# A change to a kernel

A Trainium2 kernel in raw Bass. Each change is traced through the code before it is run; then its result is given, and at the end why.

## The inputs

From the reference program:

~~~python
kernel_name = 'mk_recurrent_d2_jaxref_r8_5f2796'
~~~

The reference program's inputs, by name, type and shape:

~~~text
L0_attn_x: float32 [8, 512, 128]
L0_attn_down_w: float32 [128, 64]
L0_attn_down_b: float32 [64]
L0_attn_up_w: float32 [64, 128]
L0_attn_up_b: float32 [128]
L0_attn_norm1_w: float32 [64]
L0_attn_norm2_w: float32 [128]
L0_attn_qkv1_w: float32 [32, 96]
L0_attn_qkv1_b: float32 [96]
L0_attn_proj1_w: float32 [32, 32]
L0_attn_proj1_b: float32 [32]
L0_attn_rpb1: float32 [19, 8]
L0_attn_qkv2_w: float32 [32, 96]
L0_attn_qkv2_b: float32 [96]
L0_attn_proj2_w: float32 [32, 32]
L0_attn_proj2_b: float32 [32]
L0_attn_rpb2: float32 [39, 8]
L0_attn_ffn_w1: float32 [128, 256]
L0_attn_ffn_b1: float32 [256]
L0_attn_ffn_w2: float32 [256, 128]
L0_attn_ffn_b2: float32 [128]
L0_ffn_gate_w: float32 [8, 128]
L0_ffn_gate_b: float32 [8]
L0_ffn_w1: float32 [8, 256, 128]
L0_ffn_b1: float32 [8, 256]
L0_ffn_w3: float32 [8, 256, 128]
L0_ffn_b3: float32 [8, 256]
L0_ffn_w2: float32 [8, 128, 128]
L0_ffn_b2: float32 [8, 128]
L0_ffn_sw1: float32 [256, 128]
L0_ffn_sb1: float32 [256]
L0_ffn_sw3: float32 [256, 128]
L0_ffn_sb3: float32 [256]
L0_ffn_sw2: float32 [128, 128]
L0_ffn_sb2: float32 [128]
L1_attn_wq: float32 [128, 128]
L1_attn_wk: float32 [128, 128]
L1_attn_wv: float32 [128, 128]
L1_attn_wo: float32 [128, 128]
L1_attn_pope_bias: float32 [16, 8]
L1_ffn_ln_weight: float32 [128]
L1_ffn_router_w: float32 [128, 8]
L1_ffn_w1: float32 [8, 128, 352]
L1_ffn_w3: float32 [8, 128, 352]
L1_ffn_w2: float32 [8, 352, 128]
~~~

## The kernel

This version passes the check below. Parts that the changes do not touch are left out, as marked.

~~~python
from contextlib import ExitStack
import numpy as np
import concourse.bass as bass
from concourse import mybir
F32 = mybir.dt.float32
F32R = mybir.dt.float32r
I32 = mybir.dt.int32
ALU = mybir.AluOpType
ACT = mybir.ActivationFunctionType
AX = mybir.AxisListType
B, T, D = 8, 512, 128
NT = T // 128
TILES = B * NT
E = 8
WIN = (10, 20)
# ... lines 16 to 27 left out
BLK = 512
NBLK = (2 * B * T + E * (BLK - 1)) // BLK
SLOTS = NBLK * BLK
# ... lines 31 to 34 left out
FF = 352
FCH = [(0, 128), (128, 128), (256, 96)]
NCH = len(FCH)
PARTS = NBLK * NCH
V_W = H1 * (HD1 + 1) + 32 - (HD1 + 1)
SROWS = 48
UNITS = 2 * B
STEPS = 32
TAIL_AT = {1: 0, 3: 1, 5: 2, 7: 3, 9: 4, 11: 5, 13: 6}
PASS_AT = (2, 6, 12, 16)
LEAD = 20
def plan0():
# ... lines 47 to 56 left out
    for b in range(B + 1):
        for n in range(FRONT):
# ... lines 59 to 68 left out
            if b < B and n == 9:
                out.append(("split", b))
    while passed < PASSES + 3:
        out.append(("pass", passed))
# ... lines 73 to 138 stand in the diff
        if what == "norm":
            uses.append(("xnt", a[0]))
        elif what == "route":
            uses.append(("prefix",))
# ... lines 143 to 146 left out
    return {use: n for n, use in enumerate(uses)}
def turns1(plan):
    uses = []
    for what, *a in plan:
        if what == "norm":
# ... lines 152 to 173 stand in the diff
        "logits down gpair lpair y qkv S aux_full xit_tp "
        "logits1 h0_full h1_full ms st pv y1",
    "ScalarE":
        "init_a lexp qkv_sb wexp0 wexp1 h3g h3l th yev sqs0 xit split_hi gth "
        "lexp1 xrh sexp soft ex oe y1ev gth1",
    "GpSimd":
        "rstd rstd_xi rstd0 pstep wsub1 wpv1 rstd1 emb_k sl init_p",
    "VectorE":
        "init_v stats xn xi_raw xi_sq xi prod S_sb wmax0 wmax1 wsub0 wsum0 wsum1 wpv0 wout0 wout1 "
        "lsub hot eb pos gw gused lused gg lc a x1 h0 s_done split_lo gsum x0 step "
        "stats1 xn1 h lsub1 hot1 eb1 pos1 gw1 emb_q hi lo mx m2 fused ot gsum1 out",
    "the last reader of a shared bank":
        "aux_free h0_free h1_free",
# ... lines 187 to 193 stand in the diff
    with ctx:
        sem = {n: ctx.enter_context(nc.semaphore(n)) for n in " ".join(SIGNALS.values()).split()}
        def sb(name, shape, dt=F32, where=ctx):
            return where.enter_context(nc.sbuf_tensor(name, shape, dt))
        XS0D = nc.dram_tensor("XS0D", (SLOTS, D), F32, kind="Internal").ap()
        XS1D = nc.dram_tensor("XS1D", (SLOTS, D), F32, kind="Internal").ap()
        Y0D = nc.dram_tensor("Y0D", (SLOTS, D), F32, kind="Internal").ap()
        Y1D = nc.dram_tensor("Y1D", (SLOTS, D), F32, kind="Internal").ap()
        W1SD = nc.dram_tensor("W1SD", (E, 128, 4 * FF), F32, kind="Internal").ap()
        blocks = lambda d: d.rearrange("(j p t) d -> j p t d", p=128, t=NT)
        X = sb("X", [128, TILES, 128])
        XN = sb("XN", [128, TILES, 128])
        XNT = sb("XNT", [128, B, T])
        IDENT = sb("IDENT", [128, 128])
        ONES = sb("ONES", [128, 128])
# ... lines 209 to 212 left out
        LNW = sb("LNW", [128, 1])
        ROUTW = sb("ROUTW", [128, E])
        WATT = sb("WATT", [128, 6, 128])
        TRIG = sb("TRIG", [128, 4, T])
# ... lines 217 to 231 left out
        with ExitStack() as one:
# ... lines 233 to 244 left out
            ROWS = sb0("ROWS", [1, 3, 128])
            ALROW = sb0("ALROW", [1, 128])
            RPB = [sb0(f"RPB{r}", [128, 2 * WIN[r] - 1]) for r in range(2)]
            BIAS = [sb0(f"BIAS{r}", [128, WIN[r], WIN[r]]) for r in range(2)]
# ... lines 249 to 255 left out
            WB = sb0("WB", [128, 4, WB_W])
# ... lines 257 to 288 left out
        KS = sb1("KS", [128, 3, 4, T], F32R)
        V = sb1("V", [128, 2, NT, V_W])
        MAG = sb1("MAG", [128, 4, T])
        EH = sb1("EH", [128, 4, T])
# ... lines 293 to 299 left out
        A4 = sb1("A4", [128, 3, T])
        YE1 = sb1("YE1", [128, 2, NT, 128])
        XS1 = sb1("XS1", [128, 2, NT, 128])
        W2 = sb1("W2", [128, 2, NCH, 128])
# ... lines 304 to 307 left out
        XRH = sb1("XRH", [128, 2, T], F32R)
        XRL = sb1("XRL", [128, 2, T], F32R)
        WH = sb1("WH", [128, 2, 4, FF], F32R)
        TH1 = sb1("TH1", [128, 2, T])
        SL = sb1("SL", [128, 2, T])
        YGF = A4[:, 0:2, :].rearrange("p k (t d) -> p k t d", t=NT)
        PS = ctx.enter_context(nc.psum_tensor("PS", [128, 8, 512], F32))
        first, second = plan0(), plan1()
        AUX, SHARED = turns0(first), turns1(second)
# ... lines 317 to 320 left out
        def bc(ap, shape, axis):
            return ap.unsqueeze(axis).to_broadcast(shape)
# ... lines 323 to 325 left out
        def bank_filled(eng, *use):
            n = SHARED[use]
            eng.wait_ge(sem[f"h{n % 2}_full"], n // 2 + 1)
            return PS[:, 5 + n % 2, :], sem[f"h{n % 2}_free"]
        def layer0_over(eng):
            eng.wait_ge(sem["s_done"], B)
            eng.wait_ge(sem["yev"], PASSES)
# ... lines 333 to 338 left out
        def _(sp):
            x_t = A["x"].rearrange("(g p) d -> p g d", p=128)
            y_t = A["y"].rearrange("(b t p) d -> b p t d", b=B, t=NT)
            def load(dst, src, name):
                sp.dma_start(dst, src).then_inc(sem[name], 16)
# ... lines 344 to 367 left out
            sp.wait_ge(sem["init_p"], 1)
# ... lines 369 to 382 left out
            def passing(k):
                j = k - B + 2
                if 0 <= j < NBLK:
                    if j == 0:
                        sp.wait_ge(sem["eb"], 1)
                    if j >= 4:
                        sp.wait_ge(sem["y"], B + j - 4 + 1)
# ... lines 390 to 392 left out
                    if j == 0:
                        sp.wait_ge(sem["sent"], 16 * 2 * TILES)
                    if j >= 2:
                        sp.wait_ge(sem["aux_full"], AUX["xs", B + j - 2] + 1)
                    load(XS[:, j % 2], blocks(XS0D)[j], f"xs{j % 2}")
                j = k - B - 3
                if 0 <= j < NBLK:
                    sp.wait_ge(sem["yev"], B + j + 1)
                    load(blocks(Y0D)[j], YE[:, j % 2], f"sto{j % 2}")
            def split(e):
                sp.wait_ge(sem["split_lo"], e + 1)
# ... lines 404 to 411 left out
                elif what == "split":
                    split(*a)
# ... lines 414 to 421 stand in the diff
                    sp.wait_ge(sem[part], b + 1)
                    for dst, at, low in ((QS, 0, (0, 0, 1)), (KS, 2, (0, 1, 0))):
                        for r in range(3):
                            for par in range(2):
                                row = 64 * par + 16 * r
# ... lines 427 to 429 left out
            def turn(u):
                for part in range(2):
                    sp.wait_ge(sem["m2"], 2 * u + part + 1)
                    for par in range(2):
                        row = 64 * par + SROWS + part
                        at = 32 * (u % 2) + 4 * par
                        load(QS[row:row + 1, u % 3].bitcast(F32), M2[at:at + 4, part, :], f"mst{u % 3}")
            def weights(j):
                e = sp.value_load(EB[1][0:1, j:j + 1], min_val=0, max_val=E - 1)
                load(WH[:, j % 2].rearrange("p s f -> p (s f)").bitcast(F32),
# ... lines 440 to 473 stand in the diff
            sp.wait_ge(sem["stored"], 16 * B)
        @block.tensor
        def _(pe):
            def signal(ins, name):
                ins.then_inc(sem[name], 1)
# ... lines 479 to 488 left out
            def turned(out, src):
                for t in range(NT):
                    ins = pe.transpose(out[:, 128 * t:128 * t + 128], src[:, t, :], IDENT[:])
                return ins
# ... lines 493 to 496 left out
            def norm(b):
# ... lines 498 to 500 left out
            def down(b):
                pe.wait_ge(sem["aux_free"], AUX["xnt", b] + 1)
                signal(tok_matmul(tiles(LG[0], b), XNT[:, b], GATEW[:]), "logits")
# ... lines 504 to 526 left out
                        pe.wait_ge(sem["prod"], NCHUNK * b + c + 1)
# ... lines 528 to 533 left out
            def tail(b, k):
                if k == 0:
                    bank = aux("proj", b)
# ... lines 537 to 566 left out
            def passing(k):
                if k < PASSES:
# ... lines 569 to 575 left out
                    for pair, (used, full) in enumerate((("gused", "gpair"), ("lused", "lpair"))):
                        if k:
                            pe.wait_ge(sem[used], k)
                        for m in range(2):
                            at = 128 * (2 * pair + m)
                            ins = pe.matmul(PS[:, 2 * pair + m, :], w[:, at:at + 128], x, start=True, stop=True)
                        signal(ins, full)
                if B <= k + 1 < PASSES:
                    j = k + 1 - B
                    out = aux("xs", k + 1)
                    pe.wait_ge(sem[f"xs{j % 2}"], 16 * (j // 2 + 1))
                    signal(turned(out, XS[:, j % 2]), "aux_full")
                p = k - 2
                if 0 <= p < PASSES:
                    pe.wait_ge(sem["a"], p + 1)
                    if p:
                        pe.wait_ge(sem["yev"], p)
                    else:
                        pe.wait_ge(sem["lsub"], 1)
                    w, row = (WS0, ROWS[:, 2]) if p < B else (WB[:, (p - B) % 4], B2R[:, (p - B) % 4])
# ... lines 596 to 620 left out
            def bank(*use):
                n = SHARED[use]
                if n >= 2:
                    pe.wait_ge(sem[f"h{n % 2}_free"], n // 2)
                return PS[:, 5 + n % 2, :], f"h{n % 2}_full"
            def norm1(b):
                out, full = bank("xnt", b)
                pe.wait_ge(sem["xn1"], b + 1)
                signal(turned(out, X1N[:, b % 2]), full)
            def logits1(b):
# ... lines 631 to 641 stand in the diff
            def row_max(u, i):
                s = STEPS * u + i
                hp, t, par = i // 8, i // 2 % 4, i % 2
                if i == 0:
                    pe.wait_ge(sem[f"stk{u % 3}"], 16 * 12 * (u // 3 + 1))
# ... lines 647 to 651 left out
            def turn(u):
                out, full = bank("turn", u)
                pe.wait_ge(sem["mx"], STEPS * (u + 1))
# ... lines 655 to 657 left out
            def attend(m):
                u, n = divmod(m, 8)
                g, k = divmod(n, NT)
                pe.wait_ge(sem["ex"], 4 * m + 4)
                if n == 0:
                    filled = SHARED["v", u // 2]
                    pe.wait_ge(sem[f"h{filled % 2}_free"], filled // 2 + 1)
                if k == 0 and m:
                    pe.wait_ge(sem["oe"], 2 * u + g)
                for a in range(4):
                    at = (8 * (u % 2) + 4 * g + a) * (HD1 + 1)
                    ins = pe.matmul(PS[32 * a:32 * a + 32, 4, :], V[:, u // 2 % 2, k, at:at + 32], P[:, m % 2, a, :],
                                    start=k == 0, stop=k == NT - 1)
                signal(ins, "pv")
            def scores(u, i):
                n, half = divmod(i, 2)
                g, k = divmod(n, NT)
# ... lines 675 to 680 stand in the diff
                        pe.wait_ge(sem["ex"], s - 1)
                    rows = slice(64 * (a % 2), 64 * (a % 2) + SROWS + 2)
# ... lines 683 to 732 stand in the diff
                elif what == "logits":
                    logits1(*a)
                elif what == "route":
                    out, full = bank("prefix")
# ... lines 737 to 743 left out
                    row_max(*a)
                elif what == "turn":
# ... lines 746 to 753 stand in the diff
                    out, full = bank("ott", a[0])
                    pe.wait_ge(sem["ot"], 4 * a[0] + 4)
                    signal(turned(out, OT), full)
                elif what == "wo":
                    out, full = bank("wo", a[0])
# ... lines 759 to 766 stand in the diff
                act.activation(*a, **k).then_inc(sem[name], 1)
            def norm(b):
                go("aux_free", XNT[:, b], aux_filled(act, "xnt", b), ACT.Copy)
# ... lines 770 to 789 left out
            def tail(b, k):
# ... lines 791 to 799 left out
                if k in (4, 5):
                    c = k - 4
                    go("aux_free", GL[:, c, :], aux_filled(act, ("ffn1a", "ffn1b")[c], b), ACT.Gelu,
                       bias=FB1[:, c:c + 1])
            def passing(k):
                if k < PASSES:
                    bias = WS0[:, 512:516] if k < B else WB[:, (k - B) % 4, 512:516]
                    for s, (pair, used, done) in enumerate((("gpair", "gused", "h3g"), ("lpair", "lused", "h3l"))):
                        act.wait_ge(sem[pair], k + 1)
                        if k:
                            act.wait_ge(sem[used], k)
# ... lines 811 to 832 left out
            for what, *a in first:
# ... lines 834 to 848 left out
                elif what == "pass":
                    passing(*a)
# ... lines 851 to 875 stand in the diff
                    act.wait_ge(sem["init_p"], 4)
                if b >= 2:
                    act.wait_ge(sem["pv"], 16 * (b - 1))
                heads = V[:, b % 2, :, 0:H1 * (HD1 + 1)].rearrange("p t (h d) -> p t h d", h=H1)
                act.activation(heads[:, :, :, 0:HD1], src.rearrange("p (t h d) -> p t h d", t=NT, h=H1),
                               ACT.Copy).then_inc(free, 1)
            def scores(u, i):
                n, half = divmod(i, 2)
                m = 8 * u + n
                for a in range(2 * half, 2 * half + 2):
                    s = 4 * m + a
                    act.wait_ge(sem["st"], s + 1)
# ... lines 888 to 915 stand in the diff
                    act.wait_ge(sem["gsum"], b + 1)
                    if b:
                        act.wait_ge(sem["x0"], b)
                    go("gth", OTT[:], XNT[:, b], ACT.Tanh, scale=0.5)
                elif what == "norm":
                    src, free = bank_filled(act, "xnt", a[0])
                    act.activation(XNT[:, a[0]], src, ACT.Copy).then_inc(free, 1)
# ... lines 923 to 934 stand in the diff
                    grp = a[0]
                    act.wait_ge(sem["pv"], 4 * grp + 4)
                    if grp >= 2:
# ... lines 938 to 951 stand in the diff
                    if b:
                        act.wait_ge(sem["out"], b)
                    go("gth1", TH1[:, 0, :], A4[:, 2, :], ACT.Tanh, scale=0.5)
        @block.gpsimd
        def _(pool):
            done = {}
            def go(name, ins):
                done[name] = done.get(name, 0) + 1
                ins.then_inc(sem[name], 1)
                pool.wait_ge(sem[name], done[name])
            def rsqrt(dst, src, scale, eps, name):
                go("pstep", pool.tensor_scalar(VAR[:], src, scale, eps, ALU.mult, ALU.add))
# ... lines 964 to 989 left out
            for what, *a in first:
                if what == "stats":
                    b = a[0]
                    pool.wait_ge(sem["stats"], b + 1)
# ... lines 994 to 1010 left out
                elif what == "tail" and a[1] == 2:
                    pool.wait_ge(sem["sqs0"], a[0] + 1)
# ... lines 1013 to 1020 stand in the diff
                var = tiles(MV, b)[:, :, 1]
                for n, (k, c) in enumerate(((1.0, eps), (1.0 + eps, eps * eps))):
                    go("pstep", pool.tensor_scalar(VAR[:], var, k, c, ALU.mult, ALU.add))
# ... lines 1024 to 1030 left out
            for what, *a in second:
# ... lines 1032 to 1038 left out
                elif what == "route":
                    pool.wait_ge(sem["pos1"], 2)
                elif what == "send":
                    g = a[0]
                    for k in range(2):
# ... lines 1044 to 1065 stand in the diff
                        for n in range(2):
                            pool.wait_ge(sem[f"sto1_{n}"], 16 * len(range(n, NBLK, 2)))
                        pool.wait_ge(sem["y1"], PARTS)
# ... lines 1069 to 1072 left out
        def _(dve):
            count = [0]
            def go(name, ins):
                ins.then_inc(sem[name], 1)
            def step(ins):
                count[0] += 1
                ins.then_inc(sem["step"], 1)
                dve.wait_ge(sem["step"], count[0])
# ... lines 1081 to 1098 left out
            def route(L, RT, scale):
                s3 = [128, TILES, E]
                pre = ("", "1")[L]
                dve.wait_ge(sem["logits" + pre], B)
# ... lines 1103 to 1125 left out
                if L:
                    ps, free = bank_filled(dve, "prefix")
                    freed = SHARED["prefix",] // 2 + 1
                else:
                    ps, free = aux_filled(dve, "prefix"), sem["aux_free"]
# ... lines 1131 to 1166 left out
            def combine(b, yg, gw, dst, first_adds, name):
                for k in range(2):
                    for t in range(NT):
# ... lines 1170 to 1173 left out
                        else:
                            ins = dve.scalar_tensor_tensor(dst[:, t], yg[:, k, t], w, dst[:, t], ALU.mult, ALU.add)
# ... lines 1176 to 1224 left out
                        go("prod", dve.tensor_tensor(dst, bc(q, full, 3), bc(kk, full, 2), ALU.mult))
# ... lines 1226 to 1276 left out
                    dve.wait_ge(sem["th"], e + 1)
# ... lines 1278 to 1304 left out
            for what, *a in first:
# ... lines 1306 to 1312 left out
                elif what == "down":
# ... lines 1314 to 1316 left out
                    dve.wait_ge(sem["down"], b + 1)
                    go("xi_raw", dve.tensor_tensor(tiles(XIR, b), ntok(PS[:, 4 + b % 2, 0:256]),
                                                   bc(DOWNB[:], [128, NT, 64], 1), ALU.add))
                elif what == "route":
# ... lines 1321 to 1324 left out
                    dve.wait_ge(sem["init_p"], 3)
# ... lines 1326 to 1329 left out
                elif what == "pass":
                    passing(*a)
# ... lines 1332 to 1361 stand in the diff
                step(dve.scalar_tensor_tensor(g, g, 0.5, s, ALU.mult, ALU.mult))
                go("x0" if done == "gth" else "out", dve.tensor_tensor(tiles(X, b), tiles(X, b), g, ALU.add))
            for what, *a in second:
                if what == "sum":
# ... lines 1366 to 1373 left out
                elif what == "norm":
                    b = a[0]
                    dve.wait_ge(sem["rstd1"], 2 * b + 1)
                    if b >= 2:
                        n = SHARED["xnt", b - 2]
                        dve.wait_ge(sem[f"h{n % 2}_full"], n // 2 + 1)
# ... lines 1380 to 1389 left out
                elif what == "hilo":
                    b = a[0]
                    dve.wait_ge(sem["emb_q"], b + 1)
                    dve.wait_ge(sem["emb_k"], b + 1)
# ... lines 1394 to 1396 left out
                elif what == "max":
                    u, i = a
                    s = STEPS * u + i
                    hp, t, par = i // 8, i // 2 % 4, i % 2
                    dve.wait_ge(sem["ms"], s + 1)
                    if i == 0 and u >= 2:
                        n = SHARED["turn", u - 2]
# ... lines 1404 to 1410 stand in the diff
                        dve.wait_ge(sem[f"mst{(u - 2) % 3}"], 16 * 4 * ((u - 2) // 3 + 1))
                    m2 = M2[32 * (u % 2):32 * (u % 2) + 8]
                    go("m2", dve.tensor_scalar(m2[:, 0, :].bitcast(F32R), src[0:8], -1.0, None, ALU.mult))
                    dve.wait_ge(sem["m2"], 2 * u + 1)
                    dve.scalar_tensor_tensor(m2[:, 1, :].bitcast(F32R), src[0:8], -1.0, m2[:, 0, :],
                                             ALU.mult, ALU.subtract).then_inc(free, 1)
# ... lines 1417 to 1423 stand in the diff
                    den = DEN[:, grp % 2, :].rearrange("p (t a) -> p t a", t=NT)
                    if grp % 4 == 0 and grp:
                        n = SHARED["ott", grp // 4 - 1]
                        dve.wait_ge(sem[f"h{n % 2}_full"], n // 2 + 1)
                    step(dve.reciprocal(den, o[:, :, :, HD1]))
                    dst = OT[:].rearrange("p t (h d) -> p t h d", h=H1)[:, :, 4 * (grp % 4):4 * (grp % 4) + 4]
                    dve.tensor_tensor(dst, o[:, :, :, 0:HD1], bc(den, [128, NT, 4, HD1], 3), ALU.mult).then_inc(free, 1)
# ... lines 1431 to 1438 stand in the diff
                    if b:
                        dve.wait_ge(sem["out"], b)
                    n = SHARED["wo", b]
                    dve.wait_ge(sem[f"h{n % 2}_free"], n // 2 + 1)
# ... lines 1443 to 1445 left out
def kernel(**inputs):
# ... lines 1447 to 1475 left out
    count = np.concatenate([BLK * np.arange(E), np.arange(NBLK)]).astype(np.float32)
    arrays = {
# ... lines 1478 to 1480 left out
        "count": np.tile(count, (128, 1)),
# ... lines 1482 to 1499 left out
    ins, aps = {}, {}
# ... lines 1501 to 1507 left out
~~~

## The check

Each version is built for the chip and then run in the instruction-level simulator with its race detector on. The run must end, and the outputs must be finite and agree with the reference within bounds. A version can fail by a data race, a semaphore race, a deadlock, NaN or inf, wrong values, a read of memory that it has not written, or a refusal by the build. The simulator fills memory that was never written with NaN and refuses most reads of bytes that still belong to an earlier tile.

## Change 1, to the kernel above

~~~diff
--- before.py
+++ after.py
@@ -73,66 +73,92 @@
         passed += 1
     return out
 def plan1():
-    slots = [[] for _ in range(LEAD + 16 * UNITS + 14)]
+    count = LEAD + 16 * UNITS + 16
+    early, late = [[] for _ in range(count)], [[] for _ in range(count)]
     def put(slot, *item):
-        slots[slot].append(item)
+        early[slot].append(item)
+    def after(slot, *item):
+        late[slot].append(item)
     def chain(at, b):
-        put(at, "sum", b)
-        put(at, "get", b + 2) if b + 2 < B else None
-        put(at + 1, "mix", b)
-        put(at + 1, "stats", b)
-        put(at + 2, "norm", b)
-        put(at + 3, "logits", b)
+        after(at, "sum", b)
+        after(at + 1, "mix", b)
+        after(at + 1, "stats", b)
+        if b + 1 < B:
+            after(at + 1, "get", b + 1)
+        after(at + 2, "norm", b)
+        after(at + 3, "logits", b)
     def embed(at, b):
-        put(at, "qk", b, 1)
-        put(at + 1, "qk", b, 0)
-        put(at + 3, "mag", b, 1)
-        put(at + 4, "mag", b, 0)
-        put(at + 6, "hilo", b)
+        for n, par in enumerate((2, 3, 0, 1)):
+            put(at + n, "qk", b, par)
+            put(at + n + 1, "qkev", b, par)
+        put(at + 5, "exp", b)
+        put(at + 6, "ln", b)
+        put(at + 8, "mag", b)
+        put(at + 9, "hilo", b)
     for b in range(1, B):
-        chain(0 if b == 1 else 6 + 6 * (b - 2) + 6, b)
-    put(48, "route")
+        chain(1 if b == 1 else 8 + 6 * (b - 1), b)
+    put(54, "route")
     for g in range(TILES):
-        put(50 + g, "send", g)
-    embed(4, 1)
-    put(11, "stack", 2)
-    put(4, "v", 1)
+        put(56 + g, "send", g)
+    embed(6, 1)
+    put(5, "v", 1)
+    put(6, "vev", 1)
+    put(16, "stack", 2)
     for b in range(2, B):
         embed(32 * b - 21, b)
         put(32 * b - 8, "v", b)
+        put(32 * b - 7, "vev", b)
     for u in range(3, UNITS):
-        put(LEAD + 16 * (u - 2), "stack", u)
+        put(LEAD + 16 * (u - 2) + 2, "stack", u)
     for u in range(UNITS):
         put(16 * u + 16, "turn", u)
+        after(16 * u + 16, "minus", u)
         for g in range(2):
             at = LEAD + 16 * u + 10 + 8 * g
             put(at, "oe", 2 * u + g)
-            put(at + 1, "oq", 2 * u + g)
+            after(at, "oq", 2 * u + g)
+            after(at + 1, "ot", 2 * u + g)
             if u % 2 and g:
-                put(at + 3, "out", u // 2)
+                after(at + 2, "out", u // 2)
+                after(at + 3, "outev", u // 2)
                 put(at + 4, "wo", u // 2)
-    for n in range(PARTS + 5):
-        put(86 + 2 * n, "ff", n - 2)
+                put(at + 5, "woev", u // 2)
+    start = 92
+    for j in range(NBLK):
+        at = start + 2 * (NCH * j) - 2
+        put(at - 2 if j else at, "load", j)
+        after(at, "xs", j)
+        put(at + 1, "xrl", j)
+    for q in range(PARTS):
+        at = start + 2 * q
+        put(at, "h1", q)
+        after(at + 2, "h3", q)
+        after(at + 3, "prod", q)
+        put(at + 5, "down", q)
+        if q % NCH == NCH - 1:
+            put(at + 6, "yev", q // NCH)
     for b in range(B):
-        put(244 + 5 * b if b < B - 1 else len(slots) - 1, "get1", b)
-    out = [("get", 0), ("get", 1), ("sum", 0), ("get", 2), ("mix", 0), ("stats", 0), ("norm", 0), ("logits", 0),
-           ("qk", 0, 1), ("qk", 0, 0), ("v", 0), ("mag", 0, 1), ("mag", 0, 0), ("hilo", 0), ("stack", 0), ("stack", 1)]
-    for f, extra in enumerate(slots):
+        put(start + 2 * PARTS + 9 + 4 * b if b < B - 1 else count - 1, "get1", b)
+        if b < B - 1:
+            after(start + 2 * PARTS + 12 + 4 * b, "sum1", b)
+            put(start + 2 * PARTS + 13 + 4 * b, "mix1", b)
+    out = [("get", 0), ("sum", 0), ("mix", 0), ("stats", 0), ("get", 1), ("norm", 0), ("logits", 0)]
+    for n in (2, 3, 0, 1):
+        out += [("qk", 0, n), ("qkev", 0, n)]
+    out += [("exp", 0), ("ln", 0), ("v", 0), ("vev", 0), ("mag", 0), ("hilo", 0), ("stack", 0), ("stack", 1)]
+    for f in range(count):
         n = f - LEAD
+        if 2 * f < STEPS * UNITS:
+            out.append(("max", 2 * f // STEPS, 2 * f % STEPS))
         if 0 <= n < 16 * UNITS:
             out.append(("scores", n // 16, n % 16))
-        elif n == 16 * UNITS:
-            out.append(("lastpv",))
-        out += [("max", (2 * f + s) // STEPS, (2 * f + s) % STEPS) for s in range(2) if 2 * f + s < STEPS * UNITS]
-        out += extra
-    done = [b for what, *b in out if what == "get1"]
-    assert len(done) == B
-    final = []
-    for item in out:
-        final.append(item)
-        if item[0] == "get1" and item[1]:
-            final += [("sum1", item[1] - 1), ("mix1", item[1] - 1)]
-    return final + [("sum1", B - 1), ("mix1", B - 1)]
+        if n % 2 and 1 <= n // 2 <= 8 * UNITS:
+            out.append(("pv", n // 2 - 1))
+        out += early[f]
+        if 2 * f < STEPS * UNITS:
+            out.append(("max", (2 * f + 1) // STEPS, (2 * f + 1) % STEPS))
+        out += late[f]
+    return out + [("sum1", B - 1), ("mix1", B - 1)]
 def turns0(plan):
     uses = []
     for what, *a in plan:
@@ -152,22 +178,10 @@
             uses.append(("xnt", a[0]))
         elif what == "route":
             uses.append(("prefix",))
-        elif what == "qk":
-            uses += [("qk", a[0], 2 * a[1] + par) for par in range(2)]
-        elif what in ("v", "turn", "oq"):
-            uses.append((what, a[0]))
         elif what == "out":
             uses.append(("ott", a[0]))
-        elif what == "wo":
-            uses.append(("wo", a[0]))
-        elif what == "ff":
-            q = a[0]
-            if 0 <= q < PARTS:
-                uses.append(("h1", q))
-            if 0 <= q - 1 < PARTS:
-                uses.append(("h3", q - 1))
-            if (q + 2) % NCH == 0 and (q + 2) // NCH < NBLK:
-                uses.append(("xs", (q + 2) // NCH))
+        elif what in ("qk", "v", "turn", "oq", "wo", "h1", "h3", "xs"):
+            uses.append((what, *a))
     return {use: n for n, use in enumerate(uses)}
 SIGNALS = {
     "TensorE":
@@ -187,7 +201,7 @@
     "DMA":
         "x_in0 x_in1 x_in2 x_in3 w_a w_b w_c zero0 zero1 sent wb0 wb1 wb2 wb3 xs0 xs1 sto0 sto1 yg0 yg1 "
         "staged split_out sent1 wh0 wh1 xs1_0 xs1_1 sto1_0 sto1_1 ygf "
-        "stk0 stk1 stk2 mst0 mst1 mst2 stored",
+        "stk0 stk1 stk2 mst0 mst1 mst2 ones stored",
 }
 def build(nc, A):
     ctx = ExitStack()
@@ -414,8 +428,6 @@
             layer0_over(sp)
             def stack(u):
                 b, half = divmod(u, 2)
-                if u == 0:
-                    sp.wait_ge(sem["init_p"], 6)
                 if u >= 3:
                     sp.wait_ge(sem["pv"], 8 * (u - 2))
                 for part, src in (("hi", EH), ("lo", MAG)):
@@ -440,34 +452,33 @@
                      W1SD[bass.ds(e, 1)].rearrange("o p f -> p (o f)"), f"wh{j % 2}")
                 load(W2[:, j % 2].rearrange("p c d -> p (c d)"),
                      A["w2"][bass.ds(e, 1)].rearrange("o p f -> p (o f)"), f"wh{j % 2}")
-            def ff(q):
-                if q == -2:
+            def block_loads(j):
+                if j == 0:
                     sp.wait_ge(sem["eb1"], 1)
-                    weights(0)
+                if j >= 2:
+                    sp.wait_ge(sem["y1"], NCH * (j - 1))
+                weights(j)
+                if j == 0:
                     sp.wait_ge(sem["sent1"], 16 * 2 * TILES)
-                    load(XS1[:, 0], blocks(XS1D)[0], "xs1_0")
-                    load(XS1[:, 1], blocks(XS1D)[1], "xs1_1")
-                    weights(1)
-                j, c = divmod(q + 5, NCH)
-                if c == 0 and 2 <= j < NBLK:
+                if j >= 2:
                     n = SHARED["xs", j - 2]
                     sp.wait_ge(sem[f"h{n % 2}_full"], n // 2 + 1)
-                    load(XS1[:, j % 2], blocks(XS1D)[j], f"xs1_{j % 2}")
-                j, c = divmod(q + 2, NCH)
-                if c == 0 and 2 <= j < NBLK:
-                    sp.wait_ge(sem["y1"], NCH * (j - 1))
-                    weights(j)
-                j, c = divmod(q - 5, NCH)
-                if c == 0 and 0 <= j < NBLK:
-                    sp.wait_ge(sem["y1ev"], j + 1)
-                    load(blocks(Y1D)[j], YE1[:, j % 2], f"sto1_{j % 2}")
+                load(XS1[:, j % 2], blocks(XS1D)[j], f"xs1_{j % 2}")
+            for n in range(2):
+                row = 64 * n + SROWS
+                load(KS[row:row + 2].rearrange("p s h t -> p (s h t)").bitcast(F32).rearrange("p (c d) -> p c d", d=128),
+                     bc(ONES[0:2, :], [2, 12 * NT, 128], 1), "ones")
             for what, *a in second:
                 if what == "stack":
                     stack(*a)
-                elif what == "turn":
+                elif what == "minus":
                     turn(*a)
-                elif what == "ff":
-                    ff(*a)
+                elif what == "load":
+                    block_loads(*a)
+                elif what == "yev":
+                    j = a[0]
+                    sp.wait_ge(sem["y1ev"], j + 1)
+                    load(blocks(Y1D)[j], YE1[:, j % 2], f"sto1_{j % 2}")
                 elif what == "mix1":
                     sp.wait_ge(sem["out"], a[0] + 1)
                     load(y_t[a[0]], tiles(X, a[0]), "stored")
@@ -631,11 +642,9 @@
                 n = SHARED["xnt", b]
                 pe.wait_ge(sem[f"h{n % 2}_free"], n // 2 + 1)
                 signal(tok_matmul(tiles(LG[1], b), XNT[:, b], ROUTW[:]), "logits1")
-            def qk(b, which):
-                for par in range(2):
-                    n = 2 * which + par
-                    out, full = bank("qk", b, n)
-                    signal(pe.matmul(out, WATT[:, n, :], XNT[:, b], start=True, stop=True), full)
+            def qk(b, n):
+                out, full = bank("qk", b, n)
+                signal(pe.matmul(out, WATT[:, n, :], XNT[:, b], start=True, stop=True), full)
             def values(b):
                 out, full = bank("v", b)
                 signal(tok_matmul(ntok(out), XNT[:, b], WATT[:, 4, :]), full)
@@ -675,6 +684,8 @@
                 m = 8 * u + n
                 if i == 0:
                     pe.wait_ge(sem[f"mst{u % 3}"], 16 * 4 * (u // 3 + 1))
+                    if u == 0:
+                        pe.wait_ge(sem["ones"], 32)
                 for a in range(2 * half, 2 * half + 2):
                     s = 4 * m + a
                     if s >= 2:
@@ -683,50 +694,38 @@
                     hp = 2 * g + a // 2
                     signal(pe.matmul(PS[:, 2 + s % 2, :], KS[rows, u % 3, hp, 128 * k:128 * k + 128], QS[rows, u % 3, hp, :],
                                      start=True, stop=True), "st")
-                if half and m:
-                    attend(m - 1)
             def oq(grp):
                 out, full = bank("oq", grp)
                 pe.wait_ge(sem["oe"], grp + 1)
                 for t in range(NT):
                     ins = pe.transpose(out[:, 128 * t:128 * t + 128], OE[:, grp % 2, 128 * t:128 * t + 128], IDENT[:])
                 signal(ins, full)
-            def ff(q):
-                if 0 <= q < PARTS:
-                    j, c = divmod(q, NCH)
-                    f, m = FCH[c]
-                    out, full = bank("h1", q)
-                    if c == 0:
-                        pe.wait_ge(sem[f"wh{j % 2}"], 32 * (j // 2 + 1))
-                        n = SHARED["xs", j]
-                        pe.wait_ge(sem[f"h{n % 2}_free"], n // 2 + 1)
-                    for n, (w, x) in enumerate(((0, XRH), (0, XRL), (2, XRH))):
-                        ins = pe.matmul(out[0:m], WH[:, j % 2, w, f:f + m], x[:, j % 2, :], start=n == 0, stop=n == 2)
-                    signal(ins, full)
-                if 0 <= q - 1 < PARTS:
-                    j, c = divmod(q - 1, NCH)
-                    f, m = FCH[c]
-                    out, full = bank("h3", q - 1)
-                    for n, (w, x) in enumerate(((1, XRH), (1, XRL), (3, XRH))):
-                        ins = pe.matmul(out[0:m], WH[:, j % 2, w, f:f + m], x[:, j % 2, :], start=n == 0, stop=n == 2)
-                    signal(ins, full)
-                j, c = divmod(q + 2, NCH)
-                if c == 0 and j < NBLK:
-                    out, full = bank("xs", j)
-                    pe.wait_ge(sem[f"xs1_{j % 2}"], 16 * (j // 2 + 1))
-                    signal(turned(out, XS1[:, j % 2]), full)
-                if 0 <= q - 2 < PARTS:
-                    j, c = divmod(q - 2, NCH)
-                    m = FCH[c][1]
-                    pe.wait_ge(sem["fused"], q - 1)
-                    if c == 0:
-                        if j:
-                            pe.wait_ge(sem["y1ev"], j)
-                    for t in range(NT):
-                        ins = pe.matmul(PS[:, 7, 128 * t:128 * t + 128], A4[0:m, (q - 2) % 3, 128 * t:128 * t + 128],
-                                        W2[0:m, j % 2, c, :], start=c == 0 and t == 0,
-                                        stop=c == NCH - 1 and t == NT - 1, skip_group_check=True)
-                    signal(ins, "y1")
+            def hidden(which, q):
+                j, c = divmod(q, NCH)
+                f, m = FCH[c]
+                out, full = bank(("h1", "h3")[which], q)
+                if which == 0 and c == 0:
+                    pe.wait_ge(sem[f"wh{j % 2}"], 32 * (j // 2 + 1))
+                    n = SHARED["xs", j]
+                    pe.wait_ge(sem[f"h{n % 2}_free"], n // 2 + 1)
+                for n, (w, x) in enumerate(((which, XRH), (which, XRL), (2 + which, XRH))):
+                    ins = pe.matmul(out[0:m], WH[:, j % 2, w, f:f + m], x[:, j % 2, :], start=n == 0, stop=n == 2)
+                signal(ins, full)
+            def sorted_rows(j):
+                out, full = bank("xs", j)
+                pe.wait_ge(sem[f"xs1_{j % 2}"], 16 * (j // 2 + 1))
+                signal(turned(out, XS1[:, j % 2]), full)
+            def down1(q):
+                j, c = divmod(q, NCH)
+                m = FCH[c][1]
+                pe.wait_ge(sem["fused"], q + 1)
+                if c == 0 and j:
+                    pe.wait_ge(sem["y1ev"], j)
+                for t in range(NT):
+                    ins = pe.matmul(PS[:, 7, 128 * t:128 * t + 128], A4[0:m, q % 3, 128 * t:128 * t + 128],
+                                    W2[0:m, j % 2, c, :], start=c == 0 and t == 0,
+                                    stop=c == NCH - 1 and t == NT - 1, skip_group_check=True)
+                signal(ins, "y1")
             for what, *a in second:
                 if what == "norm":
                     norm1(*a)
@@ -746,8 +745,8 @@
                     turn(*a)
                 elif what == "scores":
                     scores(*a)
-                elif what == "lastpv":
-                    attend(8 * UNITS - 1)
+                elif what == "pv":
+                    attend(*a)
                 elif what == "oq":
                     oq(*a)
                 elif what == "out":
@@ -759,8 +758,14 @@
                     n = SHARED["ott", a[0]]
                     pe.wait_ge(sem[f"h{n % 2}_free"], n // 2 + 1)
                     signal(tok_matmul(ntok(out), OTT, WATT[:, 5, :]), full)
-                elif what == "ff":
-                    ff(*a)
+                elif what == "h1":
+                    hidden(0, *a)
+                elif what == "h3":
+                    hidden(1, *a)
+                elif what == "xs":
+                    sorted_rows(*a)
+                elif what == "down":
+                    down1(*a)
         @block.scalar
         def _(act):
             def go(name, *a, **k):
@@ -851,25 +856,24 @@
                 elif what == "split":
                     split(*a)
             layer0_over(act)
-            def qk(b, which):
-                if which and b:
-                    act.wait_ge(sem[f"stk{(2 * b - 2) % 3}"], 16 * 12 * ((2 * b - 2) // 3 + 1))
-                    act.wait_ge(sem[f"stk{(2 * b - 1) % 3}"], 16 * 12 * ((2 * b - 1) // 3 + 1))
-                for par in range(2):
-                    n = 2 * which + par
-                    src, free = bank_filled(act, "qk", b, n)
-                    act.activation(EH[:, n, :], src, ACT.Relu)
-                    ins = act.activation(MAG[:, n, :], src, ACT.Abs)
-                    ins.then_inc(free, 1)
-            def softplus(b, which):
-                at = slice(2 * which, 2 * which + 2)
-                n = SHARED["qk", b, 2 * which + 1]
-                act.wait_ge(sem[f"h{n % 2}_free"], n // 2 + 1)
-                n = SHARED["qk", b, 2 * which]
-                act.wait_ge(sem[f"h{n % 2}_free"], n // 2 + 1)
-                go("sexp", MAG[:, at], MAG[:, at], ACT.Exp, scale=-1.0)
-                act.wait_ge(sem["sexp"], 2 * b + 2 - which)
-                go("soft", MAG[:, at], MAG[:, at], ACT.Ln, bias=1.0)
+            def relu_abs(b, n):
+                if n == 2 and b:
+                    for u in (2 * b - 2, 2 * b - 1):
+                        act.wait_ge(sem[f"stk{u % 3}"], 16 * 12 * (u // 3 + 1))
+                src, free = bank_filled(act, "qk", b, n)
+                act.activation(EH[:, n, :], src, ACT.Relu)
+                act.activation(MAG[:, n, :], src, ACT.Abs).then_inc(free, 1)
+            def softplus(b, step):
+                for which in (1, 0):
+                    at = slice(2 * which, 2 * which + 2)
+                    if step == "exp":
+                        for n in (2 * which, 2 * which + 1):
+                            used = SHARED["qk", b, n]
+                            act.wait_ge(sem[f"h{used % 2}_free"], used // 2 + 1)
+                        go("sexp", MAG[:, at], MAG[:, at], ACT.Exp, scale=-1.0)
+                    else:
+                        act.wait_ge(sem["sexp"], 2 * b + 2 - which)
+                        go("soft", MAG[:, at], MAG[:, at], ACT.Ln, bias=1.0)
             def values(b):
                 src, free = bank_filled(act, "v", b)
                 if b == 0:
@@ -888,28 +892,25 @@
                     if m >= 2:
                         act.wait_ge(sem["pv"], m - 1)
                     go("ex", P[:, m % 2, a, :], PS[:, 2 + s % 2, :], ACT.Exp, scale=HD1 ** -0.5)
-            def ff(q):
-                if 0 <= q < PARTS:
-                    m = FCH[q % NCH][1]
-                    src, free = bank_filled(act, "h1", q)
-                    if q >= 2:
-                        act.wait_ge(sem["sl"], q - 1)
-                        act.wait_ge(sem["fused"], q - 1)
-                    act.activation(TH1[0:m, q % 2, :], src[0:m], ACT.Tanh, scale=0.5)
-                    act.activation(SL[0:m, q % 2, :], src[0:m], ACT.Copy).then_inc(free, 1)
-                j, c = divmod(q + 2, NCH)
-                if c == 0 and j < NBLK:
-                    src, _ = bank_filled(act, "xs", j)
-                    if j >= 2:
-                        n = SHARED["h3", NCH * (j - 1) - 1]
-                        act.wait_ge(sem[f"h{n % 2}_full"], n // 2 + 1)
-                    go("xrh", XRH[:, j % 2, :], src, ACT.Copy, scale=LNW[:, 0:1])
-                j, c = divmod(q - 4, NCH)
-                if c == 0 and 0 <= j < NBLK:
-                    act.wait_ge(sem["y1"], NCH * (j + 1))
-                    if j >= 2:
-                        act.wait_ge(sem[f"sto1_{j % 2}"], 16 * (j // 2))
-                    go("y1ev", YE1[:, j % 2].rearrange("p t d -> p (t d)"), PS[:, 7, :], ACT.Copy, scale=0.5)
+            def gate(q):
+                m = FCH[q % NCH][1]
+                src, free = bank_filled(act, "h1", q)
+                if q >= 2:
+                    act.wait_ge(sem["sl"], q - 1)
+                    act.wait_ge(sem["fused"], q - 1)
+                act.activation(TH1[0:m, q % 2, :], src[0:m], ACT.Tanh, scale=0.5)
+                act.activation(SL[0:m, q % 2, :], src[0:m], ACT.Copy).then_inc(free, 1)
+            def sorted_rows(j):
+                src, _ = bank_filled(act, "xs", j)
+                if j >= 2:
+                    n = SHARED["h3", NCH * (j - 1) - 1]
+                    act.wait_ge(sem[f"h{n % 2}_full"], n // 2 + 1)
+                go("xrh", XRH[:, j % 2, :], src, ACT.Copy, scale=LNW[:, 0:1])
+            def block_out(j):
+                act.wait_ge(sem["y1"], NCH * (j + 1))
+                if j >= 2:
+                    act.wait_ge(sem[f"sto1_{j % 2}"], 16 * (j // 2))
+                go("y1ev", YE1[:, j % 2].rearrange("p t d -> p (t d)"), PS[:, 7, :], ACT.Copy, scale=0.5)
             for what, *a in second:
                 if what == "sum":
                     b = a[0]
@@ -923,12 +924,12 @@
                 elif what == "route":
                     act.wait_ge(sem["lsub1"], 1)
                     go("lexp1", RT1[:, 1], RT1[:, 0], ACT.Exp)
-                elif what == "qk":
-                    qk(*a)
-                elif what == "v":
+                elif what == "qkev":
+                    relu_abs(*a)
+                elif what == "vev":
                     values(*a)
-                elif what == "mag":
-                    softplus(*a)
+                elif what in ("exp", "ln"):
+                    softplus(*a, what)
                 elif what == "scores":
                     scores(*a)
                 elif what == "oe":
@@ -938,14 +939,18 @@
                         n = SHARED["oq", grp - 2]
                         act.wait_ge(sem[f"h{n % 2}_full"], n // 2 + 1)
                     go("oe", OE[:, grp % 2, :], PS[:, 4, :], ACT.Copy)
-                elif what == "out":
+                elif what == "outev":
                     src, free = bank_filled(act, "ott", a[0])
                     act.activation(OTT[:], src, ACT.Copy).then_inc(free, 1)
-                elif what == "wo":
+                elif what == "woev":
                     src, free = bank_filled(act, "wo", a[0])
                     act.activation(XNT[:, a[0]], src, ACT.Copy).then_inc(free, 1)
-                elif what == "ff":
-                    ff(*a)
+                elif what == "h1":
+                    gate(*a)
+                elif what == "xs":
+                    sorted_rows(*a)
+                elif what == "yev":
+                    block_out(*a)
                 elif what == "sum1":
                     b = a[0]
                     act.wait_ge(sem["gsum1"], b + 1)
@@ -1013,8 +1018,6 @@
                     rsqrt(SCALES[:, 0, 0:NT], SQ[:, 1], 1.0 / 128, 1e-6, "rstd0")
             layer0_over(pool)
             go("init_p", pool.memset(V[:], 1.0))
-            for row in (32, 96):
-                go("init_p", pool.memset(KS[row:row + SROWS - 32 + 2].bitcast(F32), 1.0))
             def scales(b):
                 pool.wait_ge(sem["stats1"], b + 1)
                 eps = 1e-5
@@ -1044,22 +1047,20 @@
                         pool.indirect_dma_start(XS1D, bass.IndirectOffsetOnAxis(POS[1][:, k, g:g + 1], 0), XN[:, g, :],
                                                 None).then_inc(sem["sent1"], 16)
                 elif what == "mag":
-                    b, which = a
-                    if which:
-                        pool.wait_ge(sem["soft"], 2 * b + 1)
-                        mag, rel = MAG[:, 2:4], EH[:, 2:4]
-                        go("pstep", pool.tensor_tensor(mag, mag, rel, ALU.add))
-                        go("emb_k", pool.tensor_tensor(mag, mag, TRIG[:, 2:4], ALU.mult))
-                elif what == "ff":
+                    b = a[0]
+                    pool.wait_ge(sem["soft"], 2 * b + 1)
+                    mag, rel = MAG[:, 2:4], EH[:, 2:4]
+                    go("pstep", pool.tensor_tensor(mag, mag, rel, ALU.add))
+                    go("emb_k", pool.tensor_tensor(mag, mag, TRIG[:, 2:4], ALU.mult))
+                elif what == "h1":
                     q = a[0]
-                    if 0 <= q < PARTS:
-                        m = FCH[q % NCH][1]
-                        n = SHARED["h1", q]
-                        pool.wait_ge(sem[f"h{n % 2}_free"], n // 2 + 1)
-                        sl = SL[0:m, q % 2, :]
-                        th = TH1[0:m, q % 2, :]
-                        go("pstep", pool.tensor_tensor(th, th, sl, ALU.mult))
-                        go("sl", pool.tensor_tensor(sl, th, sl, ALU.add))
+                    m = FCH[q % NCH][1]
+                    n = SHARED["h1", q]
+                    pool.wait_ge(sem[f"h{n % 2}_free"], n // 2 + 1)
+                    sl = SL[0:m, q % 2, :]
+                    th = TH1[0:m, q % 2, :]
+                    go("pstep", pool.tensor_tensor(th, th, sl, ALU.mult))
+                    go("sl", pool.tensor_tensor(sl, th, sl, ALU.add))
                 elif what == "get1":
                     b = a[0]
                     if b == 0:
@@ -1332,30 +1333,26 @@
                 elif what == "split":
                     split(*a)
             layer0_over(dve)
-            def embed(b, which):
-                if which == 0:
-                    dve.wait_ge(sem["soft"], 2 * b + 2)
-                    mag, rel = MAG[:, 0:2], EH[:, 0:2]
-                    step(dve.tensor_tensor(mag, mag, rel, ALU.add))
-                    go("emb_q", dve.tensor_tensor(mag, mag, bc(TRIG[:, 0], [128, 2, T], 1), ALU.mult))
-            def ff(q):
-                if 0 <= q - 1 < PARTS:
-                    m = FCH[(q - 1) % NCH][1]
-                    src, free = bank_filled(dve, "h3", q - 1)
-                    dve.wait_ge(sem["sl"], q)
-                    if q - 1 >= 3:
-                        dve.wait_ge(sem["y1"], q - 3)
-                    dve.tensor_tensor(A4[0:m, (q - 1) % 3, :], src[0:m], SL[0:m, (q - 1) % 2, :], ALU.mult
-                                      ).then_inc(free, 1)
-                    n = SHARED["h3", q - 1]
-                    dve.wait_ge(free, n // 2 + 1)
-                    dve.sem_inc(sem["fused"], 1)
-                j, c = divmod(q + 2, NCH)
-                if c == 0 and j < NBLK:
-                    src, free = bank_filled(dve, "xs", j)
-                    dve.wait_ge(sem["xrh"], j + 1)
-                    dve.scalar_tensor_tensor(XRL[:, j % 2, :], src, LNW[:, 0:1], XRH[:, j % 2, :].bitcast(F32),
-                                             ALU.mult, ALU.subtract).then_inc(free, 1)
+            def embed(b):
+                dve.wait_ge(sem["soft"], 2 * b + 2)
+                mag, rel = MAG[:, 0:2], EH[:, 0:2]
+                step(dve.tensor_tensor(mag, mag, rel, ALU.add))
+                go("emb_q", dve.tensor_tensor(mag, mag, bc(TRIG[:, 0], [128, 2, T], 1), ALU.mult))
+            def prod(q):
+                m = FCH[q % NCH][1]
+                src, free = bank_filled(dve, "h3", q)
+                dve.wait_ge(sem["sl"], q + 1)
+                if q >= 3:
+                    dve.wait_ge(sem["y1"], q - 2)
+                dve.tensor_tensor(A4[0:m, q % 3, :], src[0:m], SL[0:m, q % 2, :], ALU.mult).then_inc(free, 1)
+                n = SHARED["h3", q]
+                dve.wait_ge(free, n // 2 + 1)
+                dve.sem_inc(sem["fused"], 1)
+            def sorted_rest(j):
+                src, free = bank_filled(dve, "xs", j)
+                dve.wait_ge(sem["xrh"], j + 1)
+                dve.scalar_tensor_tensor(XRL[:, j % 2, :], src, LNW[:, 0:1], XRH[:, j % 2, :].bitcast(F32),
+                                         ALU.mult, ALU.subtract).then_inc(free, 1)
             def mix(b, g, th, s, done):
                 dve.wait_ge(sem[done], b + 1)
                 step(dve.scalar_tensor_tensor(g, ntok(th), 1.0, g, ALU.add, ALU.mult))
@@ -1404,7 +1401,7 @@
                         dve.wait_ge(sem[f"h{n % 2}_full"], n // 2 + 1)
                     go("mx", dve.tensor_reduce(MX[:, u % 2, t, 4 * par + hp:4 * par + hp + 1], PS[:, s % 2, :], AX.X,
                                                ALU.max))
-                elif what == "turn":
+                elif what == "minus":
                     u = a[0]
                     src, free = bank_filled(dve, "turn", u)
                     if u >= 2:
@@ -1417,7 +1414,7 @@
                     n = SHARED["turn", u]
                     dve.wait_ge(free, n // 2 + 1)
                     dve.sem_inc(sem["m2"], 1)
-                elif what == "oq":
+                elif what == "ot":
                     grp = a[0]
                     src, free = bank_filled(dve, "oq", grp)
                     o = src.rearrange("p (t a r) -> p t a r", t=NT, a=4)
@@ -1431,8 +1428,10 @@
                     n = SHARED["oq", grp]
                     dve.wait_ge(free, n // 2 + 1)
                     dve.sem_inc(sem["ot"], 1)
-                elif what == "ff":
-                    ff(*a)
+                elif what == "prod":
+                    prod(*a)
+                elif what == "xrl":
+                    sorted_rest(*a)
                 elif what == "sum1":
                     b = a[0]
                     dve.wait_ge(sem["ygf"], 16 * 8 * (b + 1))
~~~

### Trace

1. The diff in order.
- `plan1`: two lists per slot, `early` and `late`. Fills and evictions of the shared banks (`PS[:, 5 + n % 2]`) become separate items: `qk`/`qkev`, `v`/`vev`, `turn`/`minus`, `oq`/`ot`, `out`/`outev`, `wo`/`woev`, `h3`/`prod`, `xs`/`xrl`.
- `turns1`: one `SHARED` number per fill item, in plan order.
- `SIGNALS`: adds `ones`.
- sync queue: the `init_p >= 6` wait goes; two DMAs write KS rows 48-49 and 112-113 from `ONES`; `ff` becomes `load` and `yev`.
- TensorE: `qk` does one fill per item; `scores` waits for `ones`; `pv` is an item; `ff` is split into `h1`, `h3`, `xs`, `down`.
- ScalarE: evictions move to `qkev`, `vev`, `outev`, `woev`; `exp`/`ln` replace `mag`; `gate`, `sorted_rows`, `block_out` are separate.
- GpSimd: the two KS memsets go; `mag` and `h1` lose their inner guards.
- VectorE: `embed`, `prod`, `sorted_rest`, `minus`, `ot`.

2. Are the KS ones rows written, in full and in time? The destination row has 3·4·512 = 6144 floats, viewed as 48 × 128. The source is `bc(ONES[0:2, :], [2, 12*NT, 128], 1)`, so 2 × 48 × 128. The shapes agree. A repeated source is legal for a DMA. Two DMAs give 16 + 16 = 32, and `pe.wait_ge(sem["ones"], 32)` stands before the first `scores`. That waits for the full total of both, so no partial count can meet it. The `stack` DMAs write rows 64·par + 16·r for r = 0..2, that is 0-47 and 64-111, so nothing overlaps rows 48-49 or 112-113.

3. Does removing the memsets break an `init_p` count? `values(0)` waits `init_p >= 4`. VectorE waits for 3 in layer 0, and the V memset supplies the fourth. The removed increments were 5 and 6, whose only printed waiter besides Pool's own `go`, `sp.wait_ge(sem["init_p"], 6)`, is removed too. The initialisation of `ONES` and the rest of `layer0_over` are left out, so nothing is claimed about them beyond the printed waits.

4. The rule for the shared banks. TensorE runs `if n >= 2: pe.wait_ge(sem[f"h{n % 2}_free"], n // 2)`, so fill n blocks until fill n-2 has been evicted. Every engine walks the same plan in order. Therefore the eviction item of fill n-2 should stand before fill n in the plan, or at least be reachable by its engine without anything that TensorE does after fill n. Since fills and evictions are now separate items, this needs checking by slot.

Within slot f the order is: `max`, `scores`, `pv`, `early[f]`, second `max`, `late[f]`. Items within a list stand in call order: chains, embeds, stacks, turns, then `oe`/`oq`/`ot`.

5. First trips. The opening list alternates `qk` and `qkev`, then `v`, `vev`; it closes. Slot 3 late: `norm` 1, filled and evicted in one item. Slot 5: `v` 1. Slot 6 early: `qk` (1,2), then `vev` 1. Slot 7 early: `qkev` (1,2), then `qk` (1,3). At most two fills are open and the older is evicted before the third; it closes. Slot 16: `turn` 0 early, then late `norm` 2 and `minus` 0: fills n and n+1, then eviction of n. It closes, the next fill being `norm` 3 in slot 22.

6. Slots 28 to 42. `norm` 4 at 28 late; `oq` 0 at 20+0+10 = 30 late with `ot` 0 at 31 late; `turn` 1 at 32 early with `minus` 1 at 32 late; `norm` 5 at 34 late; `oq` 1 at 38 late with `ot` 1 at 39 late; `norm` 6 at 40 late. No fill finds its bank still held. `stack` 3 at slot 38 waits `pv >= 8`; `pv` 7 is issued at n = 17, slot 37, before it.

7. Slots 43 to 47, where three schedules meet.
- `embed(32 * b - 21, b)` with b = 2 starts at 43: `qk` (2,2) at 43, (2,3) at 44, (2,0) at 45, (2,1) at 46, all early. Their `qkev` stand at 44, 45, 46 and 47, early.
- `chain(8 + 6 * (b - 1), b)` with b = 7 starts at 44, so `after(at + 2, "norm", b)` puts `norm` 7 in late[46].
- `oq` with u = 1, g = 0 has at = 20 + 16 + 10 = 46, so `after(at, "oq", 2)` puts `oq` 2 in late[46], behind `norm` 7.

The fill order is then `qk` (2,1) = X in early[46], `xnt` 7 = X+1 in late[46], `oq` 2 = X+2 in late[46]. `qk` (2,0), fill X-1, is evicted at early[46], so `norm` 7 can fill.

8. Can `oq` 2 fill? It has the same bank as X and waits `h{X%2}_free >= X // 2 + 1`, since (X+2)//2 = X//2 + 1. Earlier fills of that parity account for X // 2 frees; the missing one is X's own, made by `relu_abs(2, 1)`: `act.activation(MAG[:, n, :], src, ACT.Abs).then_inc(free, 1)`. That item is in early[47].

9. Can ScalarE reach early[47] while TensorE stands at late[46]? In slot 47, `scores` comes before `early`. Here n = 47 - 20 = 27, so the item is `("scores", 1, 11)`. On ScalarE, n = 5, half = 1, m = 8 + 5 = 13, a = 2 and 3: s = 54 and 55. `act.wait_ge(sem["st"], s + 1)` needs `st >= 55`. The matmul that makes the 55th `st` belongs to TensorE's own slot 47 `scores`, behind `oq` 2 in TensorE's program. TensorE's `scores` up to slot 46 have made s up to 53, so `st` stands at 54.

So TensorE waits for ScalarE's free of X, and ScalarE waits for a `st` that TensorE issues later. Could another increment of that free semaphore come? Frees count evictions of filled banks; the next fill of that parity is `oq` 2 itself, and `xnt` 7 is of the other parity. Nor can the queue help: the wait stands on TensorE ahead of its later matmuls, and the Trainium skill describes MATMULs as starting in program order, only LDWEIGHTS being pulled ahead. The cycle closes with no dependence on timing.

10. The remaining places, briefly. In slots 56-59, `v` 2 (56 early), `out` 0 (56 late), `vev` (57 early), `outev` (57 late), `wo` (58 early), `woev` (59 early): each eviction comes soon enough. The A4 ring in `prod` waits `y1 >= q - 2` before reuse of slot q % 3, consistent with `down1`. Neither precedes slot 46.

11. Weighing. The ones DMA closes by `pe.wait_ge(sem["ones"], 32)`. The certain fault is the cycle at slots 46/47, before any output is stored: `oq` 2 waits for `qkev` (2,1), which stands behind `scores` (1,11) on ScalarE. A deadlock is forecast.

Verdict before the run: it deadlocks (chance of passing: 4 in 100).

### Result

The version deadlocked.

~~~text
DeadlockException: Deadlock detected!
simulate(): machine quiescent with 11 timeline(s) still parked — deadlock:
  Core 0: PE waits for ACT, ACT waits for PE.
  Core 0: PE is stuck at I-3756 (EventSemaphore, just before kernel.py:701): h0_free (Sem198) is 12 and must be >= 13. ACT I-8666 (Activation, kernel.py:865) would add 1, but comes 5 instructions after I-8659, where ACT is stuck; 124 more instructions would add to it.
  Core 0: ACT is stuck at I-8659 (EventSemaphore, just before kernel.py:772): st (Sem113) is 54 and must be >= 55. PE I-3764 (Matmult, kernel.py:695) would add 1, but comes 6 instructions after I-3756, where PE is stuck; 457 more instructions would add to it.
  Core 0: DVE is stuck at I-14344 (TensorReduce, kernel.py:1402): ms (Sem112) is 94 and must be >= 95. PE I-3762 (Matmult, kernel.py:659) would add 1, but comes 5 instructions after I-3756, where PE is stuck; 417 more instructions would add to it.
  Core 0: PL is stuck at I-11514 (TensorTensor, kernel.py:1053): soft (Sem132) is 4 and must be >= 5. ACT I-8686 (Activation, kerne
~~~

## Trying a fix

Steps 7 to 9 of the trace found this cycle. PE's `h0_free` 12 of 13 is `oq` 2, fill 26, waiting for fill 24, `qk` (2,1). ACT's `st` 54 of 55 is `scores` (1,11), ahead of that `qkev`. DVE's `ms` and the cut PL line follow. Step 10 missed the same slip in slot 102: `oq` 9, `xs` 2 and `h3` 4 fill there, before `ot` 9 in slot 103. Moving one slot would not cure both, so the plan itself must put each eviction before the second next fill.

~~~diff
--- before.py
+++ after.py
@@ -159,5 +159,20 @@
             out.append(("max", (2 * f + 1) // STEPS, (2 * f + 1) % STEPS))
         out += late[f]
-    return out + [("sum1", B - 1), ("mix1", B - 1)]
+    evict = {"qk": "qkev", "v": "vev", "turn": "minus", "oq": "ot", "out": "outev", "wo": "woev",
+             "h3": "prod", "xs": "xrl"}
+    ordered, fills, emitted = [], [], set()
+    for item in out:
+        if item in emitted:
+            continue
+        what = item[0]
+        if what in evict or what in ("norm", "route", "h1"):
+            if len(fills) >= 2 and fills[-2] is not None and fills[-2] not in emitted:
+                ordered.append(fills[-2])
+                emitted.add(fills[-2])
+            fills.append((evict[what], *item[1:]) if what in evict else None)
+        ordered.append(item)
+        if what in evict.values():
+            emitted.add(item)
+    return ordered + [("sum1", B - 1), ("mix1", B - 1)]
 def turns0(plan):
     uses = []
~~~

Every engine now meets the eviction of fill n-2 before fill n, so `qkev` (2,1) precedes `oq` 2 and `ot` 9 precedes `h3` 4. Fill order, and with it `SHARED`, is unchanged, and each eviction still appears once. The printed waits inside moved evictions name earlier items. The first run ended in slot 46, so the later half, the `ones` rows against left-out layer 0 memory, and left-out waits remain the risk. A pass is more likely than not. Chance of passing: 72 in 100.

The patched version passed the check.

The pass confirms that the deadlock is gone and that the outputs, computed with the `ones` rows, stay within bounds; the patched version was not run on a chip. The patch cures the fault: only evictions that came too late move, which gives up the later places that the change chose for them. The cure at slot 102 was not tested alone. "The first run ended in slot 46" holds for TensorE only: ScalarE and VectorE stood in slot 47.

## Why change 1 failed

The deciding rule is the code's `pe.wait_ge(sem[f"h{n % 2}_free"], n // 2)`: fill n needs the eviction of fill n-2, and nothing on the evicting engine ahead of that eviction may wait for TensorE work behind fill n. Before the change one `qk`, `oq` or `ff` item held a fill and its eviction, or kept them in a fixed order, so the slots could not pull them apart.

A chip would likely hang too (not run): the waits are semaphore instructions in each engine's own stream, and the Trainium skill's hang guide lists an unsatisfiable set of semaphore waits as a cause.

The trace in hindsight. The forecast was right, and steps 7 to 9 decided it. Step 2's "that is 0-47 and 64-111" rests partly on left-out lines, since the printed `stack` loop shows only the starting rows. The first run did pass the `ones` wait, since `st` had reached 54, but it compared no output and never reached the later slots. Step 10 looked at slots 56 to 59 and at the A4 ring, but not at slot 102, where `oq`, `xs` and `h3` all fill before an eviction. The patched version leaves the ones rows alone, orders the whole plan, and passes.

To carry over. When a fill and its eviction of a two-bank ring become separate plan items, check, for each fill, that the eviction of the fill two earlier stands before it in the plan, counting every other kind of item that takes a turn in between. An eviction that stands later is safe only if nothing ahead of it on its engine waits, directly or through another engine, for work behind that fill.
